# Context attention, quantised feed-forward and mixing layers, then expert-choice routed MLPs

A Trainium2 kernel in raw Bass, and a series of changes to it. Each change is traced through the code, then its result is given.

The kernel runs as one hand-written program per engine, and across engines the order comes from semaphores that instructions raise. In the first phase a software-pipelined loop over `k` takes tiles of 128 tokens through normalisation, ReLU attention against context keys, a quantised feed-forward layer, a mixing layer and gate logits. Most matrix products use high and low parts of each operand: the scalar engine writes most high parts (the vector engine writes `s_h`), and the vector or Pool engine writes the low parts. The vector engine then takes the best 128 tokens of each logit segment, and a bitonic merge joins the segments for each batch and expert. In the second phase the selected tokens are gathered, passed through three expert layers whose weights rotate through five slots, and added into the output by indirect DMA.

## The inputs

The reference program's inputs, by name, type and shape:

~~~text
x: float32 [2, 2048, 512]
ctx_1024: float32 [2, 128, 512]
mask_1xSxS2_ff0: float32 [1, 2048, 128]
L0_xattn_kernel_q: float32 [1, 1, 512, 512]
L0_xattn_kernel_k: float32 [1, 1, 512, 512]
L0_xattn_kernel_v: float32 [1, 1, 512, 512]
L0_xattn_bias_q: float32 [512]
L0_xattn_bias_k: float32 [512]
L0_xattn_bias_v: float32 [512]
L0_ffn_weight: float32 [512, 512]
L0_ffn_bias: float32 [512]
L1_xattn_W: float32 [512, 1024]
L1_xattn_b: float32 [512]
L1_ffn_Wg: float32 [512, 16]
L1_ffn_bg: float32 [16]
L1_ffn_w1: float32 [16, 512, 512]
L1_ffn_b1: float32 [16, 1]
L1_ffn_w2: float32 [16, 512, 512]
L1_ffn_b2: float32 [16, 1]
L1_ffn_w3: float32 [16, 512, 512]
L1_ffn_b3: float32 [16, 1]
~~~

## The kernel

This version passes the check below. Parts that the changes do not touch are left out, as marked.

~~~python
from collections import namedtuple
from contextlib import ExitStack
import numpy as np
import concourse.bass as bass
from concourse import mybir
F32 = mybir.dt.float32
F32R = mybir.dt.float32r
FP8 = mybir.dt.float8e4
U32 = mybir.dt.uint32
ALU = mybir.AluOpType
ACT = mybir.ActivationFunctionType
AX_X = mybir.AxisListType.X
P = 128
QBLK = 32
FP6_MAX = 7.5
FP6_TO_FP8 = 64.0
SCALE_FLOOR = 1e-30
LN_EPS = 1e-5
LOWEST = -3.0e38
def build(nc, io):
    B, S, D = io.x.shape
    KEYS = io.mask_t.shape[0]
    E = io.wg.shape[1]
    TOP = P
    C = D // P
    GRP = 4
    GT = GRP * P
    N = B * S // P
    G = N // GRP
    GB = G // B
    NB = D // QBLK
    SEG = G * E
    ROWS = B * E
    CB = B * KEYS
    assert D == 512 and KEYS == P and SEG == P and C == GRP and S % GT == 0
    ctx = ExitStack()
    sem_names = """
        c_ident c_misc c_wg c_ctx c_vbias c_late c_wq0 c_wq1 c_wk c_wv c_wf c_wc1 c_wc2
        a_set d_set g_set p_set d_chain g_chain
        p_av p_t1 p_t2 p_t3 p_q p_f p_c p_s p_seg
        d_x1 d_st1 d_st2 d_st3 d_st4 d_lo1 d_lo2 d_lo3 d_lg d_x2 d_x3 d_xs d_q8 d_amax d_s d_shi
        a_xn1 a_xc a_xn4 a_hi1 a_hi2 a_hi3 a_q a_s a_l a_seg
        g_r1 g_r2 g_r3 g_r4 g_b4 g_x1b g_xd g_qlo g_x2b s_lo
        k_top k_cand k_is k_step k_low k_high m_dif m_low k_sum k_exp k_tr k_out k_pos a_soft
        a_w d_w g_w p_tok a_thi d_tlo a_h d_hlo p_h p_y d_y
    """.split()
    sm = namedtuple("Semaphores", sem_names)(*[ctx.enter_context(nc.semaphore(n)) for n in sem_names])
    XR = 10
    RAW = 3
    WR = 5
    sem_x = [ctx.enter_context(nc.semaphore(f"x_in{i}")) for i in range(XR)]
    sem_mask = [ctx.enter_context(nc.semaphore(f"mask_in{i}")) for i in range(2)]
    sem_seg = [ctx.enter_context(nc.semaphore(f"logits_out{i}")) for i in range(2)]
    sem_bn = [ctx.enter_context(nc.semaphore(f"sums{i}")) for i in range(4)]
    sem_x3 = [ctx.enter_context(nc.semaphore(f"x3_out{i}")) for i in range(2)]
    sem_xn4 = [ctx.enter_context(nc.semaphore(f"xn4_out{i}")) for i in range(2)]
    sem_raw = [ctx.enter_context(nc.semaphore(f"raw_in{i}")) for i in range(RAW)]
    sem_tok = [[ctx.enter_context(nc.semaphore(f"tok_in{i}{b}")) for b in range(B)] for i in range(2)]
    sem_add = [ctx.enter_context(nc.semaphore(f"added{b}")) for b in range(B)]
    top = [-(-nc.sbuf_base // 64) * 64]
    def place(name, shape, dt=F32, at=None):
        size = int(np.prod(shape[1:])) * mybir.dt.size(dt)
        off = top[0] if at is None else at
        if at is None:
            top[0] = off + -(-size // 32) * 32
        return nc.alloc_sbuf_tensor_at(name, shape, dt, offset=off)
# ... lines 67 to 98 left out
    HALF = D // 2
    WIDE = HALF + 2 * E
# ... lines 101 to 135 left out
    KB = 1024
# ... lines 137 to 176 left out
    def banks(*names):
        return [ctx.enter_context(nc.psum_tensor(n, [P, GT], F32)) for n in names]
    ps = banks(*[f"bank{i}" for i in range(6)])
    ps_cs = ctx.enter_context(nc.psum_tensor("banks67", [P, 2 * GT], F32))
# ... lines 181 to 186 left out
    def chunked(w):
        return w.rearrange("(c p) n -> p c n", p=P)
    def rows_on_all(v, n):
        return v.rearrange("(a n) -> a n", a=1).to_broadcast([P, n])
    def link(eng, ins, sem, chain):
        chain[0] += 1
        ins.then_inc(sem, 1)
        eng.wait_ge(sem, chain[0])
    def three_passes(pe, out, pairs):
        last = None
        n = 0
        for a_h, a_l, b_h, b_l in pairs:
            for a, b in ((a_h, b_h), (a_h, b_l), (a_l, b_h)):
                last = pe.matmul(out, a, b, start=(n == 0), stop=(n == 3 * len(pairs) - 1))
                n += 1
        return last
    def four_transposes(pe, bank, src):
        for c in range(C):
            last = pe.transpose(bank[:, c * P:(c + 1) * P], src[:, c * P:(c + 1) * P], ident[:, :])
        return last
    def blocks(t):
        return t.rearrange("p (n k) -> p n k", k=QBLK)
    def spread(s, n):
        return s.unsqueeze(2).to_broadcast([P, n, QBLK])
    def in4(bank):
        return bank[:, :].rearrange("p (c t) -> p c t", c=C)
    def batch(k):
        return k // (N // B)
    def cols(j):
        return slice((j % GRP) * P, (j % GRP + 1) * P)
    LAST = N + 3
    def valid(j):
        return 0 <= j < N
    def q_of(n):
        return n // GRP, n % GRP, n
    def q_units(k):
        if k < 3:
            return {1: [q_of(5), q_of(6)], 2: [q_of(7)]}.get(k, [])
        return [q_of(k + GRP + 1)] if k + GRP + 1 < N else []
    def scores_of(k):
        g = (k + 1) // GRP
        return g if (k + 1) % GRP == 0 and 0 <= g < G else None
    def ahead(k):
        return k >= N - 8 and scores_of(k) is None
    def parts_of(k):
        g = (k - 6) // GRP
        return g if (k - 6) % GRP == 0 and 0 <= g < G else None
    def logits_of(k):
        return parts_of(k - 1)
    def counts(order):
        at = {what: n + 1 for n, what in enumerate(order.split())}
        at["all"] = len(order.split())
        return at
    A = counts("wq0 wq1 k0 k1 k2 k3 wsum v0 wf0 wf1 wf2 wf3 wcn v1 wc0 wc1 gt wc2 wc3 crow row0 row1")
    V = counts("wgc wq0 wq1 wf8 va0 v0 wf0 wf1 wf2 wf3 va1 mean wc0 wc1 v1 w1g wc2 wc3 cbcol cg")
    T = counts("wgm k0 k1 k2 k3 v0 wf0 wf1 wf2 wf3 v1 wc0 wc1 gt w1g wc2 wc3 crow col row0 cg row1")
    GS = counts("half mean k01 k23 wf")
    Stage = namedtuple("Stage", "va vb ia ib high_v high_i low_v low_i shape")
    def merge_stages():
        two = lambda t: t[:, 0:2 * TOP].rearrange("p (a t) -> p a t", a=2)
        one = lambda t: t[:, 0:TOP]
        cv, ci = cand[:, :, 0:TOP], cand[:, :, TOP:2 * TOP]
        stages = [Stage(cv[:, 0::2, :], cv[:, 1::2, ::-1], ci[:, 0::2, :], ci[:, 1::2, ::-1],
                        two(lv[0]), two(li[0]), None, None, two)]
        now = 0
        reach = TOP // 2
        while reach:
            def half(t, h, s=reach):
                return t[:, :].rearrange("p (n h s) -> p n h s", h=2, s=s)[:, :, h, :]
            def part(t, s=reach):
                return t[:, 0:TOP].rearrange("p (n s) -> p n s", s=s)
            a, b, c, d = lv[now], li[now], lv[1 - now], li[1 - now]
            stages.append(Stage(half(a, 0), half(a, 1), half(b, 0), half(b, 1),
                                half(c, 0), half(d, 0), half(c, 1), half(d, 1), part))
            now = 1 - now
            reach //= 2
        a, b = lv[now], li[now]
        stages.append(Stage(a[:, 0:TOP], a[:, 2 * TOP - 1:TOP - 1:-1], b[:, 0:TOP], b[:, 2 * TOP - 1:TOP - 1:-1],
                            top_v[:, :], top_i[:, :], None, None, one))
        return stages
    order = [(0, 0), (0, 1)]
    for e in range(1, E):
        order += [(e, 0), (e - 1, 2), (e, 1)]
    order += [(E - 1, 2)]
    when = {w: i for i, w in enumerate(order)}
    AHEAD = 3
    def lo_done(eng, i):
        if i < AHEAD:
            eng.wait_ge(sm.g_w, i + 1)
        else:
            eng.wait_ge(sm.d_w, i - AHEAD + 1)
    def phase1_over(eng):
# ... lines 279 to 287 left out
    def bank1(j):
        return ps_ta if j in (1, 3) else ps_tb
    def used(eng, i):
        e, layer = order[i]
        if layer == 2:
            eng.wait_ge(sm.p_y, B * (e + 1))
        else:
            eng.wait_ge(sm.p_h, 4 * e + 2 * layer + 2)
    block = ctx.enter_context(nc.Block())
    @block.sync
    def _(sp):
        def load_x(j):
            if j >= XR:
                sp.wait_ge(sm.d_x1, j - XR + 1)
            sp.dma_start(x_in[j % XR][:, :], x_tiles[j]).then_inc(sem_x[j % XR], 16)
        def load_mask(g):
            if g >= 2:
                sp.wait_ge(sm.d_s, g - 1)
            s = (g % GB) * GT
            sp.dma_start(mask[g % 2][:, :], io.mask_t[:, s:s + GT]).then_inc(sem_mask[g % 2], 16)
# ... lines 308 to 368 left out
        for i in range(RAW):
            load_raw(i)
        sp.wait_ge(sm.k_top, 1)
        sp.wait_ge(sm.a_soft, 1)
        sp.dma_start(cand[:, :, :], pack[:, :]).then_inc(sm.k_cand, 16)
        for i in range(RAW, len(order)):
            load_raw(i)
    @block.tensor
    def _(pe):
        def keep_warm(n, w, bank):
            for _ in range(n):
                pe.matmul(bank[:, :], w[:, 0, 0:P], w[:, 0, :], start=True, stop=True)
# ... lines 381 to 469 left out
            def high(d):
                for a in range(2):
                    last = pe.matmul(both_halves[:, a, 0:WIDE], xh[:, d, :], wc_h[:, d, a, :],
                                     start=(d == 0), stop=(d == C - 1))
                return last
            def low_weights(d):
                for a in range(2):
                    pe.matmul(both_halves[:, a, 0:HALF], xh[:, d, :], wc_l[:, d, a * HALF:(a + 1) * HALF],
                              start=False, stop=False)
            def low_tokens(d):
                pe.matmul(both_halves[:, 0, 0:WIDE], xl[:, d, :], wc_h[:, d, 0, :], start=False, stop=False)
                pe.matmul(both_halves[:, 1, 0:HALF], xl[:, d, :], wc_h[:, d, 1, 0:HALF], start=False, stop=False)
# ... lines 482 to 489 left out
        def logit_rows(g):
            pe.wait_ge(sm.d_lg, g + 1)
            pe.wait_ge(sm.d_lo3, min(GRP * g + 6, N))
            pe.transpose(ps_ta[0:E * GRP, 0:P], lg_t[:, :], ident[:, :]).then_inc(sm.p_seg, 1)
# ... lines 494 to 513 left out
        def turned(bank, w, kc):
            for oc in range(C):
                last = pe.transpose(bank[:, oc * P:(oc + 1) * P], w[:, oc, kc * P:(kc + 1) * P], ident[:, :])
            last.then_inc(sm.p_set, 1)
# ... lines 518 to 539 left out
        def mix_gate():
            for o in range(C):
                last = pe.matmul(ps_ta[0:E, :], wgf[:, o, 0:E], stage[0][:, o, :], start=(o == 0), stop=(o == C - 1))
            last.then_inc(sm.p_set, 1)
        def mix_gate_turned():
            pe.wait_ge(sm.a_set, A["gt"])
            for c in range(C):
                last = pe.transpose(ps_ta[:, c * E:(c + 1) * E], gate_t[:, c * P:(c + 1) * P], ident[0:E, 0:E])
            last.then_inc(sm.p_set, 1)
# ... lines 549 to 555 left out
        def mean_columns():
            pe.wait_ge(sm.a_set, A["crow"])
            for o in range(C):
                last = pe.transpose(ps_s[:, o * B:(o + 1) * B], crow[:, o * P:(o + 1) * P], ident[0:B, 0:B])
            last.then_inc(sm.p_set, 1)
        def on_all(o, b):
            return cbcol[:, o * B + b:o * B + b + 1].to_broadcast([P, P])
# ... lines 563 to 575 left out
        def warm_up(n):
            for _ in range(n):
                pe.matmul(ps_q[0][:, 0:P], ident[:, :], ident[:, :], start=True, stop=True)
# ... lines 579 to 647 left out
        phase1_over(pe)
        pe.wait_ge(sm.k_sum, 1)
        pe.transpose(ps[1][:, 0:ROWS], top_i[:, :], ident[0:ROWS, 0:ROWS]).then_inc(sm.k_tr, 1)
        pe.wait_ge(sm.k_out, 1)
        pe.transpose(ps[0][:, 0:ROWS], top_v[:, :], ident[0:ROWS, 0:ROWS]).then_inc(sm.k_tr, 1)
        def tokens(e):
            for b in range(B):
                pe.wait_ge(sem_tok[e % 2][b], 16 * (e // 2 + 1))
                if e == 0:
                    pe.wait_ge(sm.k_pos, 2)
                else:
                    pe.wait_ge(sm.d_tlo, B * (e - 1) + b + 1)
                four_transposes(pe, ps_tok[b], tok[e % 2][:, b, :]).then_inc(sm.p_tok, 1)
        def weights(i):
            pe.wait_ge(sm.a_w, i + 1)
            lo_done(pe, i)
            return w_h[i % WR], w_l[i % WR]
        def hidden(e, layer):
            i = when[(e, layer)]
            wh, wl = weights(i)
            if layer == 0:
                pe.wait_ge(sm.d_tlo, B * (e + 1))
                xh, xl = tok_h, tok_l
            else:
                pe.wait_ge(sm.d_hlo, 4 * e + 2)
                xh, xl = h_h[0], h_l[0]
            for pair in range(2):
                n = 4 * e + 2 * layer + pair
                if n >= 4:
                    pe.wait_ge(sm.a_h, n - 3)
                for o in range(2):
                    c = 2 * pair + o
                    f = slice(c * P, (c + 1) * P)
                    last = three_passes(pe, ps_hid[n % 4][:, o * B * P:(o + 1) * B * P],
                                        [(wh[:, d, f], wl[:, d, f], xh[:, d, :], xl[:, d, :]) for d in range(C)])
                last.then_inc(sm.p_h, 1)
        def outputs(e):
            i = when[(e, 2)]
            wh, wl = weights(i)
            pe.wait_ge(sm.d_hlo, 4 * e + 4)
            for b in range(B):
                n = B * e + b
                if e >= 1:
                    pe.wait_ge(sm.d_y, n - 1)
                t = slice(b * P, (b + 1) * P)
                three_passes(pe, ps_y[b][:, :], [(h_h[1][:, d, t], h_l[1][:, d, t], wh[:, d, :], wl[:, d, :])
                                                 for d in range(C)]).then_inc(sm.p_y, 1)
        def last_outputs():
            e = E - 1
            wh, wl = weights(when[(e, 2)])
            for pair in range(2):
                pe.wait_ge(sm.d_hlo, 4 * e + 3 + pair)
                for b in range(B):
                    if pair == 0:
                        pe.wait_ge(sm.d_y, B * e + b - 1)
                    t = slice(b * P, (b + 1) * P)
                    for d in (2 * pair, 2 * pair + 1):
                        pe.matmul(ps_y[b][:, :], h_h[1][:, d, t], wh[:, d, :], start=(d == 0), stop=False)
                        pe.matmul(ps_y[b][:, :], h_h[1][:, d, t], wl[:, d, :], start=False, stop=False)
                        last = pe.matmul(ps_y[b][:, :], h_l[1][:, d, t], wh[:, d, :], start=False, stop=(d == C - 1))
                    if pair == 1:
                        last.then_inc(sm.p_y, 1)
        wh, _ = weights(0)
        pe.wait_ge(sm.k_pos, 2)
        keep_warm(7, wh, ps_y[0])
        tokens(0)
        keep_warm(8, wh, ps_y[0])
        for e in range(E):
            hidden(e, 0)
            if e == 0:
                keep_warm(8, wh, ps_y[0])
            if e + 1 < E:
                tokens(e + 1)
            if e >= 1:
                outputs(e - 1)
            hidden(e, 1)
        last_outputs()
    @block.scalar
    def _(act):
        def norm(which, j, src, dst, sem, g_sem):
            act.wait_ge(g_sem, j + 1)
            r = rstd[which]
            n = j % slots[which]
            scale = r_all[1][:, j:j + 1] if which == 3 else r[:, n, 1:2]
            act.activation(dst[:, :], src[:, :], ACT.Identity, bias=r[:, n, 2:3], scale=scale)\
                .then_inc(sem, 1)
        def hi(sem, dst, src):
            act.activation(dst, src, ACT.Copy).then_inc(sem, 1)
        def setup(what):
            if what in ("wq0", "wq1"):
                half = slice(0, 2) if what == "wq0" else slice(2, 4)
                act.wait_ge(sm.c_wq0 if what == "wq0" else sm.c_wq1, 16)
                hi(sm.a_set, wq_h[:, half, :], stage[0][:, half, :])
            if what in ("k0", "k1", "k2", "k3"):
                act.wait_ge(sm.c_misc, CONSTS)
                c = int(what[1])
                act.wait_ge(sm.p_set, T["k1" if c < 2 else "k3"])
                src = (ps_av, ps_f)[c // 2][:, (c % 2) * CB:(c % 2 + 1) * CB]
                act.activation(k32[:, c, :], src, ACT.Relu, bias=bk[:, c:c + 1])
                act.activation(k_h[:, c, :], src, ACT.Relu, bias=bk[:, c:c + 1]).then_inc(sm.a_set, 1)
            if what in ("v0", "v1"):
                b = int(what[1])
                act.wait_ge(sm.d_set, V["va0" if b == 0 else "va1"])
                act.activation(v_h[:, b, :], v32[:, b, :], ACT.Relu).then_inc(sm.a_set, 1)
            if what in ("wf0", "wf1", "wf2", "wf3"):
                act.wait_ge(sm.p_set, T[what])
                kc = int(what[2])
                hi(sm.a_set, wf_h[:, kc, :], ps_wf[kc][:, :])
            if what in ("wc0", "wc1", "wc2", "wc3"):
                act.wait_ge(sm.p_set, T[what])
                kc = int(what[2])
                hi(sm.a_set, wc_h[:, kc, :, 0:HALF], ps_wc[kc][:, :].rearrange("p (a n) -> p a n", a=2))
            if what == "wsum":
                act.wait_ge(sm.c_wc1, 16)
                act.wait_ge(sm.g_set, GS["k23"])
                for c in range(C):
                    last = act.activation(junk[:, c, :], stage[0][:, c, :], ACT.Copy, scale=-1.0 / D,
                                          accum_out=w1mean[:, c:c + 1])
                last.then_inc(sm.a_set, 1)
            if what == "wcn":
                act.wait_ge(sm.a_set, A["wsum"])
                for c in range(C):
                    last = act.activation(stage[0][:, c, :], stage[0][:, c, :], ACT.Identity, bias=w1mean[:, c:c + 1],
                                          scale=1.0)
                last.then_inc(sm.a_set, 1)
            if what == "gt":
                act.wait_ge(sm.p_set, T["gt"])
                hi(sm.a_set, gate_t[:, :], ps_ta[0:E, :])
            if what == "crow":
                act.wait_ge(sm.p_set, T["crow"])
                act.activation(crow[:, :], ps_s[0:B, :], ACT.Copy, scale=1.0 / KEYS).then_inc(sm.a_set, 1)
            if what in ("row0", "row1"):
                act.wait_ge(sm.p_set, T[what])
                b = int(what[3])
                hi(sm.a_set, cbias[:, b, :], (ps_c, ps_ta)[b][:, :])
        def norm1(j):
            act.wait_ge(sm.p_t1, j)
            norm(0, j, x_in[j % XR], xn1, sm.a_xn1, sm.g_r1)
        def hi1(j):
            act.wait_ge(sm.p_t1, j + 1)
            act.wait_ge(sm.p_q, max(0, GRP * (j // GRP - 1)))
            hi(sm.a_hi1, xT1[j // GRP % 2][0][:, :, cols(j)], in4(bank1(j)))
        def q_relu(g, c, n):
            if n == 0:
                act.wait_ge(sm.c_misc, CONSTS)
            act.wait_ge(sm.p_q, n + 1)
            if n >= 2:
                act.wait_ge(sm.g_qlo, n - 1)
            act.activation(q32[n % 2][:, :], ps_q[n % 2][:, :], ACT.Relu, bias=bq[:, c:c + 1])
            act.wait_ge(sm.p_s, g)
            act.activation(q_h[:, c, :], ps_q[n % 2][:, :], ACT.Relu, bias=bq[:, c:c + 1]).then_inc(sm.a_q, 1)
        def s_relu(g):
            act.wait_ge(sm.p_s, g + 1)
            act.wait_ge(sm.s_lo, 2 * g)
            act.activation(s32[:, :], ps_s[:, :], ACT.Relu, scale=float(D) ** -0.5).then_inc(sm.a_s, 1)
        act.wait_ge(sm.g_set, GS["half"])
        act.activation(warm[:, :], eps_exp[:, :], ACT.Identity, scale=1.0)
        norm1(0)
# ... lines 806 to 841 left out
        for k in range(LAST + 1):
# ... lines 843 to 869 left out
                setup("crow")
            j = k + 9
            if valid(j) and k >= 1:
                hi1(j)
            j = k - 3
            if valid(j):
                if j >= 2:
                    act.wait_ge(sem_xn4[j % 2], 16 * (j // 2))
                norm(3, j, x3[j % 2], xn4[j % 2], sm.a_xn4, sm.g_b4)
            g = scores_of(k)
            if g is not None:
                s_relu(g)
            if q_units(k):
                q_relu(*q_units(k)[0])
            j = k
            if valid(j):
                act.wait_ge(sm.p_t2, j + 1)
                act.wait_ge(sm.p_f, j)
                hi(sm.a_hi2, xd_h[:, :, :], in4(ps_tb))
            if k == 0:
                setup("v1")
            if k == 1:
                setup("wc2")
                setup("wc3")
            if k == 2:
                setup("row0")
            j = k + 10
            if valid(j) and k >= 1:
                norm1(j)
            if k == 1:
                q_relu(*q_units(k)[1])
            if k == 2:
                setup("row1")
            g = logits_of(k)
            if g is not None:
                act.wait_ge(sm.p_seg, g + 1)
                if g == 0:
                    act.wait_ge(sm.c_late, LATE)
                if g >= 2:
                    act.wait_ge(sem_seg[g % 2], 16 * (g // 2))
                act.activation(lrow[g % 2][:, :], ps_ta[0:E * GRP, 0:P], ACT.Identity, bias=bg[:, 0:1])\
                    .then_inc(sm.a_seg, 1)
        phase1_over(act)
        def split_hi(i):
            act.wait_ge(sem_raw[i % RAW], 16 * (i // RAW + 1))
            if i >= WR:
                used(act, i - WR)
            hi(sm.a_w, w_h[i % WR][:, :, :], w_raw[i % RAW][:, :, :])
        act.wait_ge(sm.k_exp, 1)
        act.activation(exps[:, :], seg[:, :], ACT.Exp, bias=negm[:, 0:1], accum_out=pack[:, 2 * TOP:2 * TOP + 1])\
            .then_inc(sm.a_soft, 1)
        for i in range(AHEAD):
            split_hi(i)
        act.wait_ge(sm.k_exp, 2)
        act.activation(eg[:, :], cand[:, :, 0], ACT.Exp, bias=gmax[:, 1:2]).then_inc(sm.a_soft, 1)
        act.wait_ge(sm.k_exp, 3)
        act.activation(ge[1][:, 0:TOP], top_v[:, :], ACT.Exp, bias=gmax[:, 1:2]).then_inc(sm.a_soft, 1)
        def token_hi(e):
            for b in range(B):
                act.wait_ge(sm.p_tok, B * e + b + 1)
                act.wait_ge(sm.p_h, max(0, 4 * (e - 1) + 2))
                hi(sm.a_thi, tok_h[:, :, b * P:(b + 1) * P], in4(ps_tok[b]))
        def relu(e, layer, pair):
            n = 4 * e + 2 * layer + pair
            act.wait_ge(sm.p_h, n + 1)
            if n >= 2:
                act.wait_ge(sm.d_hlo, n - 1)
            bias = (b1, b2)[layer][:, e:e + 1]
            act.activation(h32[n % 2][:, :], ps_hid[n % 4][:, :], ACT.Relu, bias=bias)
            if layer == 0:
                act.wait_ge(sm.p_h, 4 * e)
            else:
                act.wait_ge(sm.p_y, B * e)
            src = ps_hid[n % 4][:, :].rearrange("p (a t) -> p a t", a=2)
            act.activation(h_h[layer][:, 2 * pair:2 * pair + 2, :], src, ACT.Relu, bias=bias).then_inc(sm.a_h, 1)
        token_hi(0)
        nxt = AHEAD
# ... lines 947 to 962 left out
    def _(dve):
        chain = [0]
        def then(ins):
            link(dve, ins, sm.d_chain, chain)
        bn_count = [0] * 4
        def sums(which, j, src):
            dve.bn_stats(bn6[which][:, j % 2, :], src[:, :]).then_inc(sem_bn[which], 1)
            bn_count[which] += 1
        def mean_var(which, j, sem):
            dve.wait_ge(sem_bn[which], bn_count[which])
            dve.bn_aggr(mv[which][:, j % slots[which], :], bn6[which][:, j % 2, :]).then_inc(sem, 1)
        def stats(which, j, src, sem):
            sums(which, j, src)
            mean_var(which, j, sem)
        def lo(sem, dst, src, hi_part):
            dve.tensor_tensor(dst, src, hi_part, ALU.subtract).then_inc(sem, 1)
        def quantise_scales(am, r75, sc, rec):
            then(dve.tensor_scalar(sc, am, r75, SCALE_FLOOR, ALU.mult, ALU.max))
            then(dve.reciprocal(rec, sc))
        def setup(what):
# ... lines 983 to 1002 left out
            if what == "cg":
                dve.wait_ge(sm.p_set, T["cg"])
                dve.tensor_copy(cgrow[:, :, :], ps_s[:, 0:B * E].rearrange("p (b e) -> p b e", b=B))\
                    .then_inc(sm.d_set, 1)
# ... lines 1007 to 1010 left out
            if what in ("va0", "va1"):
                b = int(what[2])
                dve.wait_ge(sm.c_vbias, 16)
                dve.wait_ge(sm.p_set, T["v0" if b == 0 else "v1"])
                dve.tensor_tensor(v32[:, b, :], (ps_c, ps_q[1])[b][:, :], vbias[:, :], ALU.add).then_inc(sm.d_set, 1)
            if what in ("v0", "v1"):
                b = int(what[1])
# ... lines 1018 to 1038 left out
            if what == "mean":
                dve.wait_ge(sm.c_ctx, 16)
                dve.tensor_reduce(csum[:, :], ctx_raw[:, :, :].rearrange("p c (b t) -> p (c b) t", b=B),
                                  AX_X, ALU.add).then_inc(sm.d_set, 1)
        def stats1(j):
            dve.wait_ge(sem_x[j % XR], 16 * (j // XR + 1))
            stats(0, j, x_in[j % XR], sm.d_st1)
        def lo1(j):
            i = j // GRP % 2
            dve.wait_ge(sm.a_hi1, j + 1)
            lo(sm.d_lo1, xT1[i][1][:, :, cols(j)], in4(bank1(j)), xT1[i][0][:, :, cols(j)])
        def s_mask(g):
            dve.wait_ge(sm.a_s, g + 1)
            dve.wait_ge(sem_mask[g % 2], 16 * (g // 2 + 1))
            dve.tensor_tensor(s32[:, :], s32[:, :], mask[g % 2][:, :], ALU.add).then_inc(sm.d_s, 1)
            dve.wait_ge(sm.d_s, g + 1)
            dve.wait_ge(sm.p_av, GRP * g)
            dve.tensor_copy(s_h[:, :], s32[:, :]).then_inc(sm.d_shi, 1)
        def s_lo_first():
            dve.wait_ge(sm.d_shi, 1)
            dve.tensor_tensor(s_l[:, :], s32[:, :], s_h[:, :], ALU.subtract).then_inc(sm.s_lo, 2)
        stats1(0)
        stats1(1)
        stats1(2)
        stats1(3)
        lo1(0)
        lo1(1)
        lo1(2)
        lo1(3)
        setup("wgc")
        setup("wq0")
        setup("wq1")
        stats1(4)
# ... lines 1072 to 1088 left out
        def logit_parts(g):
            dve.wait_ge(sm.a_l, GRP * (g + 1))
            dve.wait_ge(sm.g_r3, GRP * (g + 1))
            four = slice(GRP * g, GRP * (g + 1))
            both = lt[g % 2]
            then(dve.tensor_tensor(lg_sum[:, :, :], both[:, :, 0:2 * E], both[:, :, 2 * E:4 * E], ALU.add))
            then(dve.tensor_tensor(lg[:, :, :], lg_sum[:, :, E:2 * E],
                                   r_all[0][:, four].unsqueeze(2).to_broadcast([P, GRP, E]), ALU.mult))
            then(dve.tensor_tensor(lg[:, :, :], lg[:, :, :], lg_sum[:, :, 0:E], ALU.add))
            then(dve.tensor_tensor(lg[:, :, :], lg[:, :, :],
                                   cgrow[:, g // GB, :].unsqueeze(1).to_broadcast([P, GRP, E]), ALU.add))
        def logit_scale(g):
# ... lines 1101 to 1103 left out
            dve.tensor_tensor(lg_t[:, :].rearrange("p (e a) -> p a e", a=GRP), lg[:, :, :],
                              r_all[1][:, four].unsqueeze(2).to_broadcast([P, GRP, E]), ALU.mult).then_inc(sm.d_lg, 1)
        def first_residual(j):
            dve.wait_ge(sm.p_av, j + 1)
            dve.wait_ge(sem_x[j % XR], 16 * (j // XR + 1))
            dve.scalar_tensor_tensor(x1[j % 2][:, :], ps_av[:, :], 0.0, x_in[j % XR][:, :], ALU.max, ALU.add)\
                .then_inc(sm.d_x1, 1)
            dve.wait_ge(sm.d_x1, j + 1)
            stats(1, j, x1[j % 2], sm.d_st2)
        first_residual(0)
        for k in range(LAST + 1):
            j = k - 3
            if valid(j):
# ... lines 1117 to 1123 left out
                dve.scalar_tensor_tensor(halves(x3[j % 2]), both_halves[:, :, 0:HALF], r_all[0][:, j:j + 1],
                                         halves(x2[j % 2]), ALU.mult, ALU.add).then_inc(sm.d_x3, 1)
            j = k - 3
            if valid(j):
# ... lines 1128 to 1164 left out
            if valid(j) and k >= 3:
                lo1(j)
            if k == 1:
                setup("wc0")
                setup("wc1")
            j = k - 1
            if valid(j):
                dve.wait_ge(sm.p_f, j + 1)
                dve.wait_ge(sm.g_x1b, j + 1)
                dve.tensor_tensor(x2[j % 2][:, :], ps_f[:, :], x1[j % 2][:, :], ALU.add).then_inc(sm.d_x2, 1)
                dve.wait_ge(sm.d_x2, j + 1)
                stats(2, j, x2[j % 2], sm.d_st3)
            if k in (1, 2):
                lo1(k + 9)
            if k == 1:
                setup("v1")
                setup("w1g")
            if k == 2:
                setup("cbcol")
            if ahead(k) and valid(k + 1):
                first_residual(k + 1)
            g = scores_of(k)
            if g is not None:
                s_mask(g)
            j = k + 10
            if valid(j) and k >= 2:
                stats1(j)
            if parts_of(k) is not None:
                logit_parts(parts_of(k))
            if valid(k):
                dve.wait_ge(sm.a_hi2, k + 1)
                lo(sm.d_lo2, xd_l[:, :, :], in4(ps_tb), xd_h[:, :, :])
            if k == 0:
                setup("mean")
            if not ahead(k) and valid(k + 1):
                first_residual(k + 1)
            if k == 1:
                stats1(11)
                setup("wc2")
                setup("wc3")
            if k == 2:
                setup("cg")
        phase1_over(dve)
        last = seg
        for r in range(TOP // 8):
            now = seg if r == 0 else left[r % 3]
            eight = pack[:, 8 * r:8 * r + 8]
            chain[0] += 1
            dve.max(eight, now[:, :]).then_inc(sm.d_chain, 1)
            if r >= 1:
                dve.max_index(pos[:, 8 * r - 8:8 * r], pack[:, 8 * r - 8:8 * r], last[:, :])
            dve.wait_ge(sm.d_chain, chain[0])
            if r == 0:
                dve.tensor_scalar(negm[:, :], pack[:, 0:1], -1.0, None, ALU.mult).then_inc(sm.k_exp, 1)
            if r + 1 < TOP // 8:
                then(dve.match_replace(left[(r + 1) % 3][:, :], eight, now[:, :], LOWEST))
            else:
                then(dve.max_index(pos[:, 8 * r:8 * r + 8], eight, now[:, :]))
            last = now
        dve.tensor_scalar(pack[:, TOP:2 * TOP], pos[:, :], segbase[:, 0:1], None, ALU.add).then_inc(sm.k_top, 1)
        dve.wait_ge(sm.k_cand, 16)
        then(dve.tensor_reduce(gmax[:, 0:1], cand[:, :, 0], AX_X, ALU.max))
        dve.tensor_scalar(gmax[:, 1:2], gmax[:, 0:1], -1.0, None, ALU.mult).then_inc(sm.k_exp, 1)
        def put(ins):
            chain[0] += 1
            ins.then_inc(sm.d_chain, 1)
            return chain[0]
        def need(n):
            dve.wait_ge(sm.d_chain, n)
        stages = merge_stages()
        values_done = chain[0]
        lows = lambda n: sum(s.low_i is not None for s in stages[:n])
        for i in range(len(stages) + 1):
            v = stages[i] if i < len(stages) else None
            w = stages[i - 1] if i >= 1 else None
            if v:
                need(values_done)
                if i >= 2:
                    dve.wait_ge(sm.m_low, lows(i - 1))
                dve.tensor_tensor(v.shape(ge[i % 2]), v.va, v.vb, ALU.is_ge).then_inc(sm.k_is, 1)
            if w:
                was_a, step = w.shape(ge[(i - 1) % 2]), w.shape(dif)
                dve.wait_ge(sm.k_is, i)
                dve.wait_ge(sm.m_dif, i)
                dve.tensor_tensor(step, was_a, step, ALU.mult).then_inc(sm.k_step, 1)
            if v:
                values_done = put(dve.tensor_tensor(v.high_v, v.va, v.vb, ALU.max))
            if w:
                dve.wait_ge(sm.k_step, i)
                dve.tensor_tensor(w.high_i, w.ib, step, ALU.add).then_inc(sm.k_high, 1)
            if v and v.low_v is not None:
                values_done = put(dve.tensor_tensor(v.low_v, v.va, v.vb, ALU.min))
            if i == len(stages) - 1:
                need(values_done)
                dve.tensor_copy(gmax[:, 2:3], gmax[:, 1:2]).then_inc(sm.k_exp, 1)
        dve.wait_ge(sm.k_high, len(stages))
        dve.wait_ge(sm.a_soft, 2)
        dve.tensor_tensor(es[:, :], eg[:, :], cand[:, :, 2 * TOP], ALU.mult).then_inc(sm.k_sum, 1)
        dve.wait_ge(sm.k_sum, 1)
        then(dve.tensor_reduce(gmax[:, 2:3], es[:, :], AX_X, ALU.add))
        then(dve.reciprocal(gmax[:, 3:4], gmax[:, 2:3]))
        dve.wait_ge(sm.k_tr, 1)
        dve.tensor_copy(ids[:, :], ps[1][:, 0:ROWS]).then_inc(sm.k_pos, 1)
        dve.wait_ge(sm.a_soft, 3)
        dve.tensor_scalar(top_v[:, :], ge[1][:, 0:TOP], gmax[:, 3:4], None, ALU.mult).then_inc(sm.k_out, 1)
        dve.wait_ge(sm.k_tr, 2)
        dve.tensor_copy(vals[:, :], ps[0][:, 0:ROWS]).then_inc(sm.k_pos, 1)
        dve.wait_ge(sm.k_pos, 2)
        def split_lo(i):
            dve.wait_ge(sm.a_w, i + 1)
            lo(sm.d_w, w_l[i % WR][:, :, :], w_raw[i % RAW][:, :, :], w_h[i % WR][:, :, :])
        def token_lo(e):
            for b in range(B):
                t = slice(b * P, (b + 1) * P)
                dve.wait_ge(sm.a_thi, B * e + b + 1)
                lo(sm.d_tlo, tok_l[:, :, t], in4(ps_tok[b]), tok_h[:, :, t])
        def hidden_lo(e, layer, pair):
            n = 4 * e + 2 * layer + pair
            dve.wait_ge(sm.a_h, n + 1)
            src = h32[n % 2][:, :].rearrange("p (a t) -> p a t", a=2)
            part = slice(2 * pair, 2 * pair + 2)
            lo(sm.d_hlo, h_l[layer][:, part, :], src, h_h[layer][:, part, :])
        def weighted(e, b):
            dve.wait_ge(sm.p_y, B * e + b + 1)
            if e >= 2:
                dve.wait_ge(sem_add[b], 16 * (e - 1))
            dve.tensor_scalar(y[e % 2][b][:, :], ps_y[b][:, :], b3[:, e:e + 1], vals[:, b * E + e:b * E + e + 1],
                              ALU.add, ALU.mult).then_inc(sm.d_y, 1)
        token_lo(0)
        nxt = AHEAD
# ... lines 1295 to 1313 left out
    def _(pool):
        chain = [0]
        def then(ins):
            link(pool, ins, sm.g_chain, chain)
        def rstd_of(which, j, d_sem, sem):
# ... lines 1319 to 1324 left out
            if which == 3:
                inverse = r_all[1][:, j:j + 1]
                pool.tensor_tensor(inverse, r[:, 0:1], eps_exp[:, :], ALU.pow).then_inc(sem, 1)
                pool.wait_ge(sem, j + 1)
                pool.tensor_scalar(r[:, 2:3], m[:, 0:1], inverse, -1.0, ALU.mult, ALU.mult).then_inc(sm.g_b4, 1)
                return
            then(pool.tensor_tensor(r[:, 1:2], r[:, 0:1], eps_exp[:, :], ALU.pow))
            if which == 1:
                pool.tensor_scalar(r[:, 2:3], r[:, 1:2], 1.0 / FP6_MAX, None, ALU.mult).then_inc(sem, 1)
            else:
                pool.tensor_scalar(r[:, 2:3], m[:, 0:1], r[:, 1:2], -1.0, ALU.mult, ALU.mult).then_inc(sem, 1)
        def lo(sem, dst, src, hi_part):
            pool.tensor_tensor(dst, src, hi_part, ALU.subtract).then_inc(sem, 1)
        pool.memset(eps_exp[:, :], -0.5).then_inc(sm.g_set, 1)
        pool.memset(mean_w[:, :], 1.0 / D).then_inc(sm.g_set, 1)
        pool.wait_ge(sm.g_set, GS["half"])
        def q_lo(g, c, n):
            pool.wait_ge(sm.a_q, n + 1)
            lo(sm.g_qlo, q_l[:, c, :], q32[n % 2][:, :], q_h[:, c, :])
        def s_lo(g):
            pool.wait_ge(sm.d_shi, g + 1)
            for t in (slice(0, P), slice(P, GT)):
                lo(sm.s_lo, s_l[:, t], s32[:, t], s_h[:, t])
        def rstd1(j):
            rstd_of(0, j, sm.d_st1, sm.g_r1)
        def rstd1_pair(j):
            r, m = rstd[0][:, j:j + 2, :], mv[0][:, j:j + 2, :]
            pool.wait_ge(sm.d_st1, j + 2)
            then(pool.tensor_scalar(r[:, :, 0], m[:, :, 1], LN_EPS, None, ALU.add))
            then(pool.tensor_tensor(r[:, :, 1], r[:, :, 0], eps_exp[:, :].to_broadcast([P, 2]), ALU.pow))
            then(pool.tensor_tensor(r[:, :, 2], m[:, :, 0], r[:, :, 1], ALU.mult))
            pool.tensor_scalar(r[:, :, 2], r[:, :, 2], -1.0, None, ALU.mult).then_inc(sm.g_r1, 2)
        rstd1(0)
        rstd1(1)
# ... lines 1359 to 1373 left out
        pool.tensor_tensor(w, wf8[:, :].rearrange("p (n k) -> p n k", k=QBLK), spread(wstat[1][:, :], C * NB),
                           ALU.mult).then_inc(sm.g_set, 1)
        def mix_bias(j):
            pool.wait_ge(sm.p_t3, j + 1)
            pool.wait_ge(sm.d_st3, j + 1)
            if j == 0:
                pool.wait_ge(sm.a_set, A["row0"])
            if j == N // B:
                pool.wait_ge(sm.a_set, A["row1"])
            pool.tensor_tensor(x2[j % 2][:, :], x2[j % 2][:, :], cbias[:, batch(j), :], ALU.add).then_inc(sm.g_x2b, 1)
        for k in range(LAST + 1):
            if valid(k):
# ... lines 1386 to 1397 left out
            if valid(k):
                pool.wait_ge(sm.a_xc, k + 1)
                if k == 0:
                    pool.wait_ge(sm.c_late, LATE)
                pool.tensor_tensor(x1[k % 2][:, :], x1[k % 2][:, :], fbias[:, :], ALU.add).then_inc(sm.g_x1b, 1)
            if valid(k - 1):
                rstd_of(2, k - 1, sm.d_st3, sm.g_r3)
# ... lines 1405 to 1416 left out
        def gather(e):
            if e >= 2:
                pool.wait_ge(sm.p_tok, B * (e - 1))
            for b in range(B):
                r = b * E + e
                pool.indirect_dma_start(
                    out=tok[e % 2][:, b, :], out_offset=None, in_=io.xn4,
                    in_offset=bass.IndirectOffsetOnAxis(ap=ids[:, r:r + 1], axis=0),
                ).then_inc(sem_tok[e % 2][b], 16)
        def add(e):
            for b in range(B):
                r = b * E + e
                pool.wait_ge(sm.d_y, B * e + b + 1)
                if e >= 1:
                    pool.wait_ge(sem_add[b], 16 * e)
                pool.indirect_dma_start(
                    out=out_rows, out_offset=bass.IndirectOffsetOnAxis(ap=ids[:, r:r + 1], axis=0),
                    in_=y[e % 2][b][:, :], in_offset=None, compute_op=ALU.add,
                ).then_inc(sem_add[b], 16)
        out_rows = io.out.rearrange("b s d -> (b s) d")
        for i in range(AHEAD):
            pool.wait_ge(sm.a_w, i + 1)
            lo(sm.g_w, w_l[i % WR][:, :, :], w_raw[i % RAW][:, :, :], w_h[i % WR][:, :, :])
        pool.wait_ge(sm.k_cand, 16)
        stages = merge_stages()
        lows = 0
        for i, s in enumerate(stages):
            step = s.shape(dif)
            pool.wait_ge(sm.k_high, i)
            pool.wait_ge(sm.m_low, lows)
            pool.tensor_tensor(step, s.ia, s.ib, ALU.subtract).then_inc(sm.m_dif, 1)
            if s.low_i is not None:
                lows += 1
                pool.wait_ge(sm.k_step, i + 1)
                pool.tensor_tensor(s.low_i, s.ia, step, ALU.subtract).then_inc(sm.m_low, 1)
        pool.wait_ge(sm.k_pos, 1)
        gather(0)
        gather(1)
        for e in range(E):
            if e + 2 < E:
                gather(e + 2)
            if e >= 1:
                add(e - 1)
        add(E - 1)
        for b in range(B):
            pool.wait_ge(sem_add[b], 16 * E)
    ctx.close()
INPUTS = [
# ... lines 1465 to 1487 left out
CONSTS = 16 * 2
LATE = 16 * 7
def kernel(**inputs):
# ... lines 1491 to 1500 left out
    for name, a in arrays.items():
        io[name] = nc.dram_tensor(name, a.shape, mybir.dt.from_np(a.dtype), kind="ExternalInput").ap()
    shape = arrays["x"].shape
    io["w"] = [io["w1"], io["w2"], io["w3"]]
    io["out"] = nc.dram_tensor("out", shape, F32, kind="ExternalOutput").ap()
    io["xn4"] = nc.dram_tensor("xn4", (shape[0] * shape[1], shape[2]), F32, kind="Internal").ap()
# ... lines 1507 to 1510 left out
~~~

## The check

Each version is built for the chip and then run in the instruction-level simulator with its race detector on. The run must end, and the outputs must be finite and agree with the reference within bounds. A version can fail by a data race (a PSUM bank conflict among them), a semaphore race, a deadlock, NaN or inf, wrong values, a read of memory that it has not written, or a refusal by the build. The simulator fills memory that was never written with NaN and refuses most reads of bytes that still belong to an earlier tile.

## Change 1, to the kernel above

This one passes the check and is taken as given; some later changes start from it.

~~~diff
--- before.py
+++ after.py
@@ -41,7 +41,7 @@
         d_x1 d_st1 d_st2 d_st3 d_st4 d_lo1 d_lo2 d_lo3 d_lg d_x2 d_x3 d_xs d_q8 d_amax d_s d_shi
         a_xn1 a_xc a_xn4 a_hi1 a_hi2 a_hi3 a_q a_s a_l a_seg
         g_r1 g_r2 g_r3 g_r4 g_b4 g_x1b g_xd g_qlo g_x2b s_lo
-        k_top k_cand k_is k_step k_low k_high m_dif m_low k_sum k_exp k_tr k_out k_pos a_soft
+        k_top k_cand k_sum k_exp k_tr k_out k_pos a_soft
         a_w d_w g_w p_tok a_thi d_tlo a_h d_hlo p_h p_y d_y
     """.split()
     sm = namedtuple("Semaphores", sem_names)(*[ctx.enter_context(nc.semaphore(n)) for n in sem_names])
@@ -241,29 +241,6 @@
     V = counts("wgc wq0 wq1 wf8 va0 v0 wf0 wf1 wf2 wf3 va1 mean wc0 wc1 v1 w1g wc2 wc3 cbcol cg")
     T = counts("wgm k0 k1 k2 k3 v0 wf0 wf1 wf2 wf3 v1 wc0 wc1 gt w1g wc2 wc3 crow col row0 cg row1")
     GS = counts("half mean k01 k23 wf")
-    Stage = namedtuple("Stage", "va vb ia ib high_v high_i low_v low_i shape")
-    def merge_stages():
-        two = lambda t: t[:, 0:2 * TOP].rearrange("p (a t) -> p a t", a=2)
-        one = lambda t: t[:, 0:TOP]
-        cv, ci = cand[:, :, 0:TOP], cand[:, :, TOP:2 * TOP]
-        stages = [Stage(cv[:, 0::2, :], cv[:, 1::2, ::-1], ci[:, 0::2, :], ci[:, 1::2, ::-1],
-                        two(lv[0]), two(li[0]), None, None, two)]
-        now = 0
-        reach = TOP // 2
-        while reach:
-            def half(t, h, s=reach):
-                return t[:, :].rearrange("p (n h s) -> p n h s", h=2, s=s)[:, :, h, :]
-            def part(t, s=reach):
-                return t[:, 0:TOP].rearrange("p (n s) -> p n s", s=s)
-            a, b, c, d = lv[now], li[now], lv[1 - now], li[1 - now]
-            stages.append(Stage(half(a, 0), half(a, 1), half(b, 0), half(b, 1),
-                                half(c, 0), half(d, 0), half(c, 1), half(d, 1), part))
-            now = 1 - now
-            reach //= 2
-        a, b = lv[now], li[now]
-        stages.append(Stage(a[:, 0:TOP], a[:, 2 * TOP - 1:TOP - 1:-1], b[:, 0:TOP], b[:, 2 * TOP - 1:TOP - 1:-1],
-                            top_v[:, :], top_i[:, :], None, None, one))
-        return stages
     order = [(0, 0), (0, 1)]
     for e in range(1, E):
         order += [(e, 0), (e - 1, 2), (e, 1)]
@@ -721,7 +698,9 @@
             if e >= 1:
                 outputs(e - 1)
             hidden(e, 1)
-        last_outputs()
+        pe.wait_ge(sm.a_h, 4 * E - 3)
+        keep_warm(12, wh, ps_hid[0])
+        outputs(E - 1)
     @block.scalar
     def _(act):
         def norm(which, j, src, dst, sem, g_sem):
@@ -1231,33 +1210,55 @@
             return chain[0]
         def need(n):
             dve.wait_ge(sm.d_chain, n)
-        stages = merge_stages()
-        values_done = chain[0]
-        lows = lambda n: sum(s.low_i is not None for s in stages[:n])
+        Stage = namedtuple("Stage", "va vb ia ib high_v high_i low_v low_i shape")
+        two = lambda t: t[:, 0:2 * TOP].rearrange("p (a t) -> p a t", a=2)
+        one = lambda t: t[:, 0:TOP]
+        cv, ci = cand[:, :, 0:TOP], cand[:, :, TOP:2 * TOP]
+        stages = [Stage(cv[:, 0::2, :], cv[:, 1::2, ::-1], ci[:, 0::2, :], ci[:, 1::2, ::-1],
+                        two(lv[0]), two(li[0]), None, None, two)]
+        now = 0
+        reach = TOP // 2
+        while reach:
+            def half(t, h, s=reach):
+                return t[:, :].rearrange("p (n h s) -> p n h s", h=2, s=s)[:, :, h, :]
+            def part(t, s=reach):
+                return t[:, 0:TOP].rearrange("p (n s) -> p n s", s=s)
+            a, b, c, d = lv[now], li[now], lv[1 - now], li[1 - now]
+            stages.append(Stage(half(a, 0), half(a, 1), half(b, 0), half(b, 1),
+                                half(c, 0), half(d, 0), half(c, 1), half(d, 1), part))
+            now = 1 - now
+            reach //= 2
+        a, b = lv[now], li[now]
+        stages.append(Stage(a[:, 0:TOP], a[:, 2 * TOP - 1:TOP - 1:-1], b[:, 0:TOP], b[:, 2 * TOP - 1:TOP - 1:-1],
+                            top_v[:, :], top_i[:, :], None, None, one))
+        values_done = ids_done = chain[0]
         for i in range(len(stages) + 1):
             v = stages[i] if i < len(stages) else None
             w = stages[i - 1] if i >= 1 else None
             if v:
                 need(values_done)
-                if i >= 2:
-                    dve.wait_ge(sm.m_low, lows(i - 1))
-                dve.tensor_tensor(v.shape(ge[i % 2]), v.va, v.vb, ALU.is_ge).then_inc(sm.k_is, 1)
+                is_a = v.shape(ge[i % 2])
+                values_done = put(dve.tensor_tensor(is_a, v.va, v.vb, ALU.is_ge))
             if w:
+                need(ids_done)
                 was_a, step = w.shape(ge[(i - 1) % 2]), w.shape(dif)
-                dve.wait_ge(sm.k_is, i)
-                dve.wait_ge(sm.m_dif, i)
-                dve.tensor_tensor(step, was_a, step, ALU.mult).then_inc(sm.k_step, 1)
+                minus = put(dve.tensor_tensor(step, w.ia, w.ib, ALU.subtract))
             if v:
                 values_done = put(dve.tensor_tensor(v.high_v, v.va, v.vb, ALU.max))
             if w:
-                dve.wait_ge(sm.k_step, i)
-                dve.tensor_tensor(w.high_i, w.ib, step, ALU.add).then_inc(sm.k_high, 1)
+                need(minus)
+                times = put(dve.tensor_tensor(step, was_a, step, ALU.mult))
             if v and v.low_v is not None:
                 values_done = put(dve.tensor_tensor(v.low_v, v.va, v.vb, ALU.min))
+            if w:
+                need(times)
+                if w.low_i is not None:
+                    put(dve.tensor_tensor(w.low_i, w.ia, step, ALU.subtract))
+                ids_done = put(dve.tensor_tensor(w.high_i, w.ib, step, ALU.add))
             if i == len(stages) - 1:
                 need(values_done)
                 dve.tensor_copy(gmax[:, 2:3], gmax[:, 1:2]).then_inc(sm.k_exp, 1)
-        dve.wait_ge(sm.k_high, len(stages))
+        need(ids_done)
         dve.wait_ge(sm.a_soft, 2)
         dve.tensor_tensor(es[:, :], eg[:, :], cand[:, :, 2 * TOP], ALU.mult).then_inc(sm.k_sum, 1)
         dve.wait_ge(sm.k_sum, 1)
@@ -1437,18 +1438,6 @@
         for i in range(AHEAD):
             pool.wait_ge(sm.a_w, i + 1)
             lo(sm.g_w, w_l[i % WR][:, :, :], w_raw[i % RAW][:, :, :], w_h[i % WR][:, :, :])
-        pool.wait_ge(sm.k_cand, 16)
-        stages = merge_stages()
-        lows = 0
-        for i, s in enumerate(stages):
-            step = s.shape(dif)
-            pool.wait_ge(sm.k_high, i)
-            pool.wait_ge(sm.m_low, lows)
-            pool.tensor_tensor(step, s.ia, s.ib, ALU.subtract).then_inc(sm.m_dif, 1)
-            if s.low_i is not None:
-                lows += 1
-                pool.wait_ge(sm.k_step, i + 1)
-                pool.tensor_tensor(s.low_i, s.ia, step, ALU.subtract).then_inc(sm.m_low, 1)
         pool.wait_ge(sm.k_pos, 1)
         gather(0)
         gather(1)
~~~

## Change 2, on top of change 1

~~~diff
--- before.py
+++ after.py
@@ -669,21 +669,6 @@
                 t = slice(b * P, (b + 1) * P)
                 three_passes(pe, ps_y[b][:, :], [(h_h[1][:, d, t], h_l[1][:, d, t], wh[:, d, :], wl[:, d, :])
                                                  for d in range(C)]).then_inc(sm.p_y, 1)
-        def last_outputs():
-            e = E - 1
-            wh, wl = weights(when[(e, 2)])
-            for pair in range(2):
-                pe.wait_ge(sm.d_hlo, 4 * e + 3 + pair)
-                for b in range(B):
-                    if pair == 0:
-                        pe.wait_ge(sm.d_y, B * e + b - 1)
-                    t = slice(b * P, (b + 1) * P)
-                    for d in (2 * pair, 2 * pair + 1):
-                        pe.matmul(ps_y[b][:, :], h_h[1][:, d, t], wh[:, d, :], start=(d == 0), stop=False)
-                        pe.matmul(ps_y[b][:, :], h_h[1][:, d, t], wl[:, d, :], start=False, stop=False)
-                        last = pe.matmul(ps_y[b][:, :], h_l[1][:, d, t], wh[:, d, :], start=False, stop=(d == C - 1))
-                    if pair == 1:
-                        last.then_inc(sm.p_y, 1)
         wh, _ = weights(0)
         pe.wait_ge(sm.k_pos, 2)
         keep_warm(7, wh, ps_y[0])
@@ -1153,23 +1138,20 @@
                 dve.tensor_tensor(x2[j % 2][:, :], ps_f[:, :], x1[j % 2][:, :], ALU.add).then_inc(sm.d_x2, 1)
                 dve.wait_ge(sm.d_x2, j + 1)
                 stats(2, j, x2[j % 2], sm.d_st3)
-            if k in (1, 2):
-                lo1(k + 9)
             if k == 1:
                 setup("v1")
                 setup("w1g")
-            if k == 2:
-                setup("cbcol")
-            if ahead(k) and valid(k + 1):
-                first_residual(k + 1)
             g = scores_of(k)
             if g is not None:
                 s_mask(g)
             j = k + 10
-            if valid(j) and k >= 2:
-                stats1(j)
+            if valid(j) and k >= 1:
+                dve.wait_ge(sem_x[j % XR], 16 * (j // XR + 1))
+                stats(0, j, x_in[j % XR], sm.d_st1)
             if parts_of(k) is not None:
                 logit_parts(parts_of(k))
+            if k == 2:
+                setup("cg")
             if valid(k):
                 dve.wait_ge(sm.a_hi2, k + 1)
                 lo(sm.d_lo2, xd_l[:, :, :], in4(ps_tb), xd_h[:, :, :])
~~~

The change deletes the uncalled `last_outputs` and, in the vector engine's main loop, drops some `lo1`, `first_residual` and `setup("cbcol")` calls, writes `stats1` inline from `k >= 1`, and adds an earlier `setup("cg")`. Two things are to be checked: whether `lo1`, `first_residual` and the first statistics run exactly once per tile, and whether `d_set` is raised once per item in the order of `V`.

In the version it starts from, `lo1(k + 9)` under `if k in (1, 2):` served tiles 10 and 11, and `lo1(j)` under `k >= 3` the later ones. Without it `d_lo1`, one per tile, stays at 10 after tile 9. `bank1(10)` is `ps_tb`, and the scalar engine reads tile 10 there in `hi1(10)` before it reads tile 1 there for `a_hi2`. `lo1(10)` is the reader that frees the bank, so the tensor engine's transposes of tile 1 hold for `d_lo1` at 11 and `p_t2` stays at 1.

In trip `k == 1` the scalar engine stands at `act.wait_ge(sm.p_t2, j + 1)`, needing 2. The vector engine stands at `dve.wait_ge(sm.a_hi2, k + 1)`, also needing 2, in front of its next `lo1`, in trip 3. The circle is closed.

Further faults lie behind that wait: tile 11's second `stats1`, no `first_residual` for tiles after `ahead(k)` trips, and, for `d_set`, `cbcol` never and `cg` twice in trip 2.

Verdict: it deadlocks.

Result: the version deadlocked.

~~~text
DeadlockException: Deadlock detected!
simulate(): machine quiescent with 11 timeline(s) still parked — deadlock:
  Core 0: DVE waits for ACT, ACT waits for PE, PE waits for DVE.
  Core 0: DVE is stuck at I-7548 (TensorTensor, kernel.py:942): a_hi2 (Sem148) is 1 and must be >= 2. ACT I-6033 (Activation, kernel.py:699) would add 1, but comes 1 instruction after I-6032, where ACT is stuck; 30 more instructions would add to it.
  Core 0: ACT is stuck at I-6032 (EventSemaphore, just before kernel.py:699): p_t2 (Sem121) is 1 and must be >= 2. PE I-888 (Matmult, kernel.py:205) would add 1, but comes 4 instructions after I-884, where PE is stuck; 30 more instructions would add to it.
[cut]
~~~

## Change 3, on top of change 1

This one passes the check and is taken as given; a later change starts from it.

~~~diff
--- before.py
+++ after.py
@@ -669,21 +669,6 @@
                 t = slice(b * P, (b + 1) * P)
                 three_passes(pe, ps_y[b][:, :], [(h_h[1][:, d, t], h_l[1][:, d, t], wh[:, d, :], wl[:, d, :])
                                                  for d in range(C)]).then_inc(sm.p_y, 1)
-        def last_outputs():
-            e = E - 1
-            wh, wl = weights(when[(e, 2)])
-            for pair in range(2):
-                pe.wait_ge(sm.d_hlo, 4 * e + 3 + pair)
-                for b in range(B):
-                    if pair == 0:
-                        pe.wait_ge(sm.d_y, B * e + b - 1)
-                    t = slice(b * P, (b + 1) * P)
-                    for d in (2 * pair, 2 * pair + 1):
-                        pe.matmul(ps_y[b][:, :], h_h[1][:, d, t], wh[:, d, :], start=(d == 0), stop=False)
-                        pe.matmul(ps_y[b][:, :], h_h[1][:, d, t], wl[:, d, :], start=False, stop=False)
-                        last = pe.matmul(ps_y[b][:, :], h_l[1][:, d, t], wh[:, d, :], start=False, stop=(d == C - 1))
-                    if pair == 1:
-                        last.then_inc(sm.p_y, 1)
         wh, _ = weights(0)
         pe.wait_ge(sm.k_pos, 2)
         keep_warm(7, wh, ps_y[0])
~~~

## Change 4, on top of change 3

~~~diff
--- before.py
+++ after.py
@@ -843,8 +843,12 @@
             g = scores_of(k)
             if g is not None:
                 s_relu(g)
+            if k == 1:
+                q_relu(*q_of(4))
             if q_units(k):
                 q_relu(*q_units(k)[0])
+            if k == 2:
+                setup("row0")
             j = k
             if valid(j):
                 act.wait_ge(sm.p_t2, j + 1)
@@ -852,16 +856,14 @@
                 hi(sm.a_hi2, xd_h[:, :, :], in4(ps_tb))
             if k == 0:
                 setup("v1")
+            j = k + 10
+            if valid(j):
+                norm1(j)
             if k == 1:
                 setup("wc2")
                 setup("wc3")
-            if k == 2:
-                setup("row0")
-            j = k + 10
-            if valid(j) and k >= 1:
-                norm1(j)
-            if k == 1:
                 q_relu(*q_units(k)[1])
+                setup("crow")
             if k == 2:
                 setup("row1")
             g = logits_of(k)
@@ -1020,7 +1022,7 @@
             dve.tensor_copy(s_h[:, :], s32[:, :]).then_inc(sm.d_shi, 1)
         def s_lo_first():
             dve.wait_ge(sm.d_shi, 1)
-            dve.tensor_tensor(s_l[:, :], s32[:, :], s_h[:, :], ALU.subtract).then_inc(sm.s_lo, 2)
+            lo(sm.s_lo, s_l[:, :], s32[:, :], s_h[:, :])
         stats1(0)
         stats1(1)
         stats1(2)
~~~

The change reorders and adds `q_relu`, `norm1` and `setup` calls in the scalar engine's main loop, and makes `s_lo_first` use `lo`, which raises `s_lo` by 1 where it was 2. Two things are to be checked: whether each `norm1`, `q_relu` and `setup` item runs once, in the order that `a_xn1`, `a_q` and `a_set` count, and whether `s_lo` reaches every value waited for.

In the version it starts from, `norm1(j)` stood under `k >= 1` and began at tile 11, and `q_units` begins at chunk 5, so tile 10 and chunk 4 are served by other calls. The new lines issue both again, and `setup("crow")` still stands above `j = k + 9`, so it runs twice. These faults all stand behind the `a_hi2` activation of trip `k == 0`.

`lo` ends in `.then_inc(sem, 1)`, so `s_lo_first` leaves `s_lo` at 1. The Pool engine's `s_lo(g)` adds one for columns `slice(0, P)` and one for the rest: a whole group counts 2. The second count must now come from `s_lo(1)`. That waits for `d_shi` at 2, from `s_mask(1)`; that waits for `a_s` at 2, from `s_relu(1)`; and that waits for `s_lo` at `2 * g` = 2.

Tile 1's columns start at `P`, so its attention product needs the second count, and the tensor engine stops there. `p_t2` does not rise, the scalar engine cannot raise `a_hi2`, the vector engine waits for it in trip 0, and the Pool engine lacks its next `d_st1`.

Verdict: it deadlocks.

Result: the version deadlocked.

~~~text
DeadlockException: Deadlock detected!
simulate(): machine quiescent with 14 timeline(s) still parked — deadlock:
  Core 0: PL waits for DVE, DVE waits for ACT, ACT waits for PE, PE waits for PL.
  Core 0: PL is stuck at I-9730 (TensorScalarPtr, kernel.py:1309): d_st1 (Sem129) is 10 and must be >= 11. DVE I-7521 (BNStatsAggregate, kernel.py:939) would add 1, but comes 7 instructions after I-7508, where DVE is stuck; 21 more instructions would add to it.
  Core 0: DVE is stuck at I-7508 (TensorTensor, kernel.py:944): a_hi2 (Sem148) is 0 and must be >= 1. ACT I-6003 (Activation, kernel.py:699)
~~~

## Change 5, to the kernel above

~~~diff
--- before.py
+++ after.py
@@ -721,7 +721,9 @@
             if e >= 1:
                 outputs(e - 1)
             hidden(e, 1)
-        last_outputs()
+        pe.wait_ge(sm.a_h, 4 * E - 3)
+        keep_warm(12, wh, ps_hid[0])
+        outputs(E - 1)
     @block.scalar
     def _(act):
         def norm(which, j, src, dst, sem, g_sem):
~~~

The change replaces the call to `last_outputs()` with a wait on `a_h`, twelve `keep_warm` matmuls into `ps_hid[0]` and a call to `outputs(E - 1)`. Two things are to be checked: whether the wait for `4 * E - 3` covers the last reads of `ps_hid[0]` before `keep_warm` writes it, and whether the `w_h` slot behind `wh` is not being rewritten while `keep_warm` reads it.

`relu` reads `ps_hid[n % 4]` in two activations, and the second raises `a_h`, so the count is `n + 1` once unit `n` has been read. Bank 0 serves `n = 4 * e`, and its last unit, `4 * E - 4`, brings the count to `4 * E - 3`, exactly the value waited for. The remaining units use banks 1 to 3, and `hidden_lo` reads `h32` instead of the bank, so nothing reads bank 0 afterwards.

`wh` comes from `weights(0)` and is `w_h[0]`; with `WR = 5`, entries 0, 5, up to 45 share it. A 512-column bank viewed with `a=2` holds two blocks of `B * P`, so `B` is 2. `two` takes two pairs of segments, so the 128 rows of `pack` fold into 32 rows of four, and `E` is 16. `order` has 48 entries. `hidden(15, 1)` is entry 46 and waits for `a_w` at 47, so only entry 47 can still be split, into slot 2. `outputs(E - 1)` then waits for `d_hlo` at 64 and raises `p_y` for each batch.

Verdict: it passes the check.

Result: the version passed the check.
